# Packed pair layout for the interaction Gram matrix, with a predicated merge, a three-deep staging ring and a re-ordered tile schedule

A Trainium2 kernel in raw Bass, reviewed for correctness before it was run.

## The reference

~~~python
import numpy as np
import jax
import jax.numpy as jnp
def _softmax(x, axis=-1):
    return jax.nn.softmax(x, axis=axis)
def _gelu(x):
    return jax.nn.gelu(x, approximate=True)
def _silu(x):
    return jax.nn.silu(x)
def _sigmoid(x):
    return jax.nn.sigmoid(x)
def _layernorm(x, axis=-1, eps=1e-05):
    m = jnp.mean(x, axis=axis, keepdims=True)
    v = jnp.var(x, axis=axis, keepdims=True)
    return (x - m) / jnp.sqrt(v + eps)
def _scatter_add(tgt, idx, src, axis=0):
    return tgt.at[idx].add(src)
def _segment_sum(src, seg, n):
    return jax.ops.segment_sum(src, seg, n)
kernel_name = 'mk_dlrm_tower_d1_rec_r8_313ef2'
def setup_inputs(seed: int=0):
    np.random.seed(seed)
    _w = jnp.asarray
    def _rec_inputs():
        import jax
        import jax.numpy as jnp
        _tk = jax.random.key(seed)
        ids = jnp.stack([jax.random.randint(jax.random.fold_in(_tk, 200 + f), (512,), 0, v, jnp.int32) for f, v in enumerate([1000, 125000, 1000, 1250, 1000, 1250, 1000, 12500, 12500, 1250, 1000, 12500, 1000, 12500, 1250, 1000, 1000, 1000, 1000, 1000, 12500, 1000, 12500, 1000, 1250, 1250])], axis=1)
        tbl_0 = 0.05 * jax.random.normal(jax.random.fold_in(_tk, 500 + 0), (1000, 128), jnp.float32)
        tbl_1 = 0.05 * jax.random.normal(jax.random.fold_in(_tk, 500 + 1), (125000, 128), jnp.float32)
        tbl_2 = 0.05 * jax.random.normal(jax.random.fold_in(_tk, 500 + 2), (1000, 128), jnp.float32)
        tbl_3 = 0.05 * jax.random.normal(jax.random.fold_in(_tk, 500 + 3), (1250, 128), jnp.float32)
        tbl_4 = 0.05 * jax.random.normal(jax.random.fold_in(_tk, 500 + 4), (1000, 128), jnp.float32)
        tbl_5 = 0.05 * jax.random.normal(jax.random.fold_in(_tk, 500 + 5), (1250, 128), jnp.float32)
        tbl_6 = 0.05 * jax.random.normal(jax.random.fold_in(_tk, 500 + 6), (1000, 128), jnp.float32)
        tbl_7 = 0.05 * jax.random.normal(jax.random.fold_in(_tk, 500 + 7), (12500, 128), jnp.float32)
        tbl_8 = 0.05 * jax.random.normal(jax.random.fold_in(_tk, 500 + 8), (12500, 128), jnp.float32)
        tbl_9 = 0.05 * jax.random.normal(jax.random.fold_in(_tk, 500 + 9), (1250, 128), jnp.float32)
        tbl_10 = 0.05 * jax.random.normal(jax.random.fold_in(_tk, 500 + 10), (1000, 128), jnp.float32)
        tbl_11 = 0.05 * jax.random.normal(jax.random.fold_in(_tk, 500 + 11), (12500, 128), jnp.float32)
        tbl_12 = 0.05 * jax.random.normal(jax.random.fold_in(_tk, 500 + 12), (1000, 128), jnp.float32)
        tbl_13 = 0.05 * jax.random.normal(jax.random.fold_in(_tk, 500 + 13), (12500, 128), jnp.float32)
        tbl_14 = 0.05 * jax.random.normal(jax.random.fold_in(_tk, 500 + 14), (1250, 128), jnp.float32)
        tbl_15 = 0.05 * jax.random.normal(jax.random.fold_in(_tk, 500 + 15), (1000, 128), jnp.float32)
        tbl_16 = 0.05 * jax.random.normal(jax.random.fold_in(_tk, 500 + 16), (1000, 128), jnp.float32)
        tbl_17 = 0.05 * jax.random.normal(jax.random.fold_in(_tk, 500 + 17), (1000, 128), jnp.float32)
        tbl_18 = 0.05 * jax.random.normal(jax.random.fold_in(_tk, 500 + 18), (1000, 128), jnp.float32)
        tbl_19 = 0.05 * jax.random.normal(jax.random.fold_in(_tk, 500 + 19), (1000, 128), jnp.float32)
        tbl_20 = 0.05 * jax.random.normal(jax.random.fold_in(_tk, 500 + 20), (12500, 128), jnp.float32)
        tbl_21 = 0.05 * jax.random.normal(jax.random.fold_in(_tk, 500 + 21), (1000, 128), jnp.float32)
        tbl_22 = 0.05 * jax.random.normal(jax.random.fold_in(_tk, 500 + 22), (12500, 128), jnp.float32)
        tbl_23 = 0.05 * jax.random.normal(jax.random.fold_in(_tk, 500 + 23), (1000, 128), jnp.float32)
        tbl_24 = 0.05 * jax.random.normal(jax.random.fold_in(_tk, 500 + 24), (1250, 128), jnp.float32)
        tbl_25 = 0.05 * jax.random.normal(jax.random.fold_in(_tk, 500 + 25), (1250, 128), jnp.float32)
        _rk = jax.random.fold_in(_tk, 7)
        r_dense_features = -0.000520686 + 1.00062 * jax.random.normal(jax.random.fold_in(_rk, 101), (512, 128), jnp.float32)
        W_top1 = 0.0405887 * jax.random.normal(jax.random.fold_in(_tk, 801), (607, 512), jnp.float32)
        W_top2 = 0.0441942 * jax.random.normal(jax.random.fold_in(_tk, 802), (512, 256), jnp.float32)
        W_top3 = 0.0625 * jax.random.normal(jax.random.fold_in(_tk, 803), (256, 1), jnp.float32)
        b_top1 = jnp.zeros((512,), jnp.float32)
        b_top2 = jnp.zeros((256,), jnp.float32)
        return (r_dense_features, ids, tbl_0, tbl_1, tbl_2, tbl_3, tbl_4, tbl_5, tbl_6, tbl_7, tbl_8, tbl_9, tbl_10, tbl_11, tbl_12, tbl_13, tbl_14, tbl_15, tbl_16, tbl_17, tbl_18, tbl_19, tbl_20, tbl_21, tbl_22, tbl_23, tbl_24, tbl_25, W_top1, b_top1, W_top2, b_top2, W_top3)
    r_dense_features, ids, tbl_0, tbl_1, tbl_2, tbl_3, tbl_4, tbl_5, tbl_6, tbl_7, tbl_8, tbl_9, tbl_10, tbl_11, tbl_12, tbl_13, tbl_14, tbl_15, tbl_16, tbl_17, tbl_18, tbl_19, tbl_20, tbl_21, tbl_22, tbl_23, tbl_24, tbl_25, W_top1, b_top1, W_top2, b_top2, W_top3 = _rec_inputs()
    def _L0_rec_setup():
        import jax, jax.numpy as jnp
        import numpy as np
        NUM_SPARSE = 26
        EMBED_DIM = 128
        BATCH = 2048
        key = jax.random.key(seed)
        k1, k2 = jax.random.split(key)
        dense_features = jax.random.normal(k1, (BATCH, EMBED_DIM), dtype=jnp.float32)
        sparse_features = jax.random.normal(k2, (BATCH, NUM_SPARSE, EMBED_DIM), dtype=jnp.float32)
        return {'dense_features': dense_features, 'sparse_features': sparse_features}
    _L0_rec_all = _L0_rec_setup()
    _L0_rec_in = {k: v for k, v in _L0_rec_all.items() if k in ()}
    del _L0_rec_all
    return {'r_dense_features': r_dense_features, 'ids': ids, 'tbl_0': tbl_0, 'tbl_1': tbl_1, 'tbl_2': tbl_2, 'tbl_3': tbl_3, 'tbl_4': tbl_4, 'tbl_5': tbl_5, 'tbl_6': tbl_6, 'tbl_7': tbl_7, 'tbl_8': tbl_8, 'tbl_9': tbl_9, 'tbl_10': tbl_10, 'tbl_11': tbl_11, 'tbl_12': tbl_12, 'tbl_13': tbl_13, 'tbl_14': tbl_14, 'tbl_15': tbl_15, 'tbl_16': tbl_16, 'tbl_17': tbl_17, 'tbl_18': tbl_18, 'tbl_19': tbl_19, 'tbl_20': tbl_20, 'tbl_21': tbl_21, 'tbl_22': tbl_22, 'tbl_23': tbl_23, 'tbl_24': tbl_24, 'tbl_25': tbl_25, 'W_top1': W_top1, 'b_top1': b_top1, 'W_top2': W_top2, 'b_top2': b_top2, 'W_top3': W_top3}
def reference(r_dense_features, ids, tbl_0, tbl_1, tbl_2, tbl_3, tbl_4, tbl_5, tbl_6, tbl_7, tbl_8, tbl_9, tbl_10, tbl_11, tbl_12, tbl_13, tbl_14, tbl_15, tbl_16, tbl_17, tbl_18, tbl_19, tbl_20, tbl_21, tbl_22, tbl_23, tbl_24, tbl_25, W_top1, b_top1, W_top2, b_top2, W_top3):
    import jax
    import jax.numpy as jnp
    def _L0_rec_ref(dense_features, sparse_features):
        import jax, jax.numpy as jnp
        import numpy as np
        NUM_SPARSE = 26
        EMBED_DIM = 128
        BATCH = 2048
        F = NUM_SPARSE + 1
        combined = jnp.concatenate([dense_features[:, None, :], sparse_features], axis=1)
        interactions = jnp.einsum('bfd,bgd->bfg', combined, combined)
        iu, ju = jnp.triu_indices(F, k=1)
        interactions_flat = interactions[:, iu, ju]
        return jnp.concatenate([dense_features, interactions_flat], axis=1)
    e = jnp.stack([tbl_0[ids[:, 0]], tbl_1[ids[:, 1]], tbl_2[ids[:, 2]], tbl_3[ids[:, 3]], tbl_4[ids[:, 4]], tbl_5[ids[:, 5]], tbl_6[ids[:, 6]], tbl_7[ids[:, 7]], tbl_8[ids[:, 8]], tbl_9[ids[:, 9]], tbl_10[ids[:, 10]], tbl_11[ids[:, 11]], tbl_12[ids[:, 12]], tbl_13[ids[:, 13]], tbl_14[ids[:, 14]], tbl_15[ids[:, 15]], tbl_16[ids[:, 16]], tbl_17[ids[:, 17]], tbl_18[ids[:, 18]], tbl_19[ids[:, 19]], tbl_20[ids[:, 20]], tbl_21[ids[:, 21]], tbl_22[ids[:, 22]], tbl_23[ids[:, 23]], tbl_24[ids[:, 24]], tbl_25[ids[:, 25]]], axis=1)
    z = _L0_rec_ref(r_dense_features, e)
    z = z.reshape(z.shape[0], -1)
    h = jnp.concatenate([z, r_dense_features], axis=1)
    h = jnp.maximum(h @ W_top1 + b_top1, 0.0)
    h = jnp.maximum(h @ W_top2 + b_top2, 0.0)
    y = h @ W_top3
    return y
_drawn_inputs = setup_inputs
def setup_inputs(seed=0):
    import zlib
    import numpy as np
    out = dict(_drawn_inputs(seed))
    spreads = {'b_top1': (0.0, 0.1), 'b_top2': (0.0, 0.1)}
    factors = {}
    for name, (base, spread) in spreads.items():
        noise = np.random.default_rng([zlib.crc32(name.encode()), seed]).standard_normal(out[name].shape)
        drawn = base * np.exp(spread * noise) if base else spread * noise
        out[name] = jnp.asarray(drawn.astype(out[name].dtype))
    for name, factor in factors.items():
        out[name] = (out[name] * factor).astype(out[name].dtype)
    return out
~~~

## The kernel before

This version passed the check below.

~~~python
import concourse.bass as bass
from concourse import mybir
from contextlib import ExitStack
P = 128
BATCH, D = 512, 128
TABLES = 26
TILES = BATCH // P
FEATURES = TABLES + 1
SLOTS = 32
H1, H2 = 512, 256
ONEHOT_TABLES = (0, 2, 4, 6, 10, 12)
GATHERED_TABLES = tuple(f for f in range(TABLES) if f not in ONEHOT_TABLES)
SLOT_TABLE = ONEHOT_TABLES + GATHERED_TABLES
N_ONEHOT, N_GATHERED = len(ONEHOT_TABLES), len(GATHERED_TABLES)
TABLE_ROWS = 1024
ROW_BLOCKS = TABLE_ROWS // P
TURN = 4
TURNS = -(-N_GATHERED // TURN)
COLUMNS = FEATURES - 1
LOW, HIGH = slice(0, 64), slice(64, 128)
QUADS = 4
CHUNKS = 4
GROUPS = P // QUADS // CHUNKS
K_TILES = -(-COLUMNS // QUADS)
PAIR_ROWS = COLUMNS
GRAM_ROWS = (QUADS - 1) * SLOTS + PAIR_ROWS
SPLIT_RING = 2
WIDE = ROW_BLOCKS * D
W_STAGES = -(-K_TILES * H1 // WIDE)
STAGES = N_ONEHOT + W_STAGES + 1
def columns_of(j):
    return len(range(j, COLUMNS, QUADS))
def schedule():
    steps = [("ids", 0), ("dense",)]
    for i in range(N_ONEHOT):
        if i + 1 < N_ONEHOT:
            steps.append(("ids", i + 1))
        steps.append(("onehot", i))
    steps += [("split_w", n) for n in range(W_STAGES + 1)]
    steps += [("turn", 0, q) for q in range(TURNS)]
    for t in range(TILES):
        ahead = [("turn", t + 1, q) for q in range(TURNS)] if t + 1 < TILES else []
        steps += [("gram", t, c) for c in range(CHUNKS)]
        for own in (("layer1", t), ("turn_h1", t), ("layer2", t), ("layer3", t)):
            if ahead:
                steps.append(ahead.pop(0))
            steps.append(own)
        steps += ahead
    return steps
STEPS = schedule()
RING = [s for s in STEPS if s[0] in ("dense", "ids", "onehot", "turn", "turn_h1")]
def drained_by(step):
    if step[0] == "turn" and step[2] % 2 == 1:
        return "vector"
    return "scalar"
def drains(step):
    upto = RING[: RING.index(step) + 1]
    return sum(drained_by(s) == drained_by(step) for s in upto)
def dlrm_tower(nc, dense, ids, ids_rows, tables, onehot_tables, w1_dense, w1_pairs, w2, w3, b1, b2,
               identity, row_numbers, row_pick, out):
    f32, f32r, f16, i32 = (mybir.dt.float32, mybir.dt.float32r, mybir.dt.float16, mybir.dt.int32)
    ALU = mybir.AluOpType
    ACT = mybir.ActivationFunctionType
    ctx = ExitStack()
    with ctx:
        def sb(name, shape, dt):
            return ctx.enter_context(nc.sbuf_tensor(name, shape, dt))
        def psum(name, shape):
            return ctx.enter_context(nc.psum_tensor(name, shape, f32))
        def sem(name):
            return ctx.enter_context(nc.semaphore(name))
        ids_sb = sb("ids_sb", [P, TILES, TABLES], i32)
        ids_int = sb("ids_int", [N_ONEHOT, BATCH], i32)
        ids_half = sb("ids_half", [N_ONEHOT, BATCH], f16)
        pick = sb("pick", [N_ONEHOT, N_ONEHOT, P], f16)
        ident = sb("ident", [P, P], f32)
        row_no = sb("row_no", [P, ROW_BLOCKS], f32)
        rows = sb("rows", [P, 2, N_GATHERED, D], f32)
        staged = sb("staged", [P, SPLIT_RING, WIDE], f32)
        table_hi = sb("table_hi", [P, SPLIT_RING, ROW_BLOCKS, D], f32r)
        table_lo = sb("table_lo", [P, SPLIT_RING, ROW_BLOCKS, D], f32r)
        ids_bc = sb("ids_bc", [P, 2, BATCH], f16)
        onehot = sb("onehot", [P, 2, ROW_BLOCKS, BATCH], f32r)
        eT = sb("eT", [P, BATCH, SLOTS], f32)
        denseT = sb("denseT", [P, TILES, QUADS, P // QUADS], f32)
        pairs = sb("pairs", [P, K_TILES, QUADS, P // QUADS], f32)
        denseT_hi = sb("denseT_hi", [P, TILES, P], f32r)
        denseT_lo = sb("denseT_lo", [P, TILES, P], f32r)
        pairs_hi = sb("pairs_hi", [P, K_TILES, QUADS, P // QUADS], f32r)
        pairs_lo = sb("pairs_lo", [P, K_TILES, QUADS, P // QUADS], f32r)
        wd = sb("wd", [P, H1], f32)
        w1_hi = sb("w1_hi", [P, K_TILES + 1, H1], f32r)
        w1_lo = sb("w1_lo", [P, K_TILES + 1, H1], f32r)
        w2_sb = sb("w2_sb", [P, H1 // P, H2], f32)
        w3_sb = sb("w3_sb", [P, H2 // P], f32)
        b1_sb = sb("b1_sb", [P, H1 // P], f32)
        b2_sb = sb("b2_sb", [P, H2 // P], f32)
        h1_rows = sb("h1_rows", [P, H1], f32)
        dense_sb = h1_rows[:].rearrange("p (t d) -> p t d", t=TILES)
        h1 = sb("h1", [P, H1 // P, P], f32)
        h2 = sb("h2", [P, H2 // P, P], f32)
        y = ids_int[0:1, :].bitcast(f32)
        ring = [psum(f"ring{n}", [P, 512]) for n in range(2)]
        gram = psum("gram", [P, 2, GROUPS, P])
        h1_ps = psum("h1_ps", [P, H1])
        h2_ps = psum("h2_ps", [P, 512])
        y_ps = h2_ps[0:1, H2:H2 + P]
        ids_landed = sem("ids_landed")
        id_rows_landed = sem("id_rows_landed")
        dense_landed = sem("dense_landed")
        stage_landed = [sem(f"stage_landed{n}") for n in range(SPLIT_RING)]
        mlp_landed = sem("mlp_landed")
        rows_landed = [[sem(f"rows_landed{t}_{q}") for q in range(TURNS)] for t in range(TILES)]
        out_written = sem("out_written")
        cleared = sem("cleared")
        ids_half_ready = sem("ids_half_ready")
        hi_ready = sem("hi_ready")
        lo_ready = sem("lo_ready")
        onehot_ready = sem("onehot_ready")
        wd_ready = sem("wd_ready")
        ring_filled = sem("ring_filled")
        drained = {"scalar": sem("drained_scalar"), "vector": sem("drained_vector")}
        dense_copied = sem("dense_copied")
        dense_lo_ready = sem("dense_lo_ready")
        gram_filled = sem("gram_filled")
        pairs_scalar = sem("pairs_scalar")
        pairs_vector = sem("pairs_vector")
        pairs_hi_ready = sem("pairs_hi_ready")
        pairs_lo_ready = sem("pairs_lo_ready")
        h1_filled = sem("h1_filled")
        h1_copied = sem("h1_copied")
        h2_filled = sem("h2_filled")
        h2_scalar = sem("h2_scalar")
        h2_vector = sem("h2_vector")
        y_filled = sem("y_filled")
        y_ready = sem("y_ready")
        block = ctx.enter_context(nc.Block())
        def tile(t):
            return slice(t * P, (t + 1) * P)
        def turned(q):
            return range(q * TURN, min((q + 1) * TURN, N_GATHERED))
        def drain_target(step):
            if step[0] == "dense":
                return eT[:, :, 0]
            if step[0] == "onehot":
                return eT[:, :, 1 + step[1]]
            _, t, q = step
            slot = 1 + N_ONEHOT + q * TURN
            n = len(turned(q))
            return eT[:, tile(t), slot:slot + n].rearrange("p b f -> p f b")
        def drain_source(step):
            bank = ring[RING.index(step) % 2]
            if step[0] == "turn":
                n = len(turned(step[2]))
                return bank[:, 0:n * P].rearrange("p (f b) -> p f b", f=n)
            return bank[:, 0:BATCH]
        def groups(c):
            return slice(c * GROUPS, (c + 1) * GROUPS)
        def pairs_parts(c, s, j):
            n = columns_of(j)
            first = s * COLUMNS + j
            src = gram[SLOTS * s:SLOTS * s + PAIR_ROWS, c % 2, :, first:first + QUADS * (n - 1) + 1:QUADS]
            return pairs[SLOTS * j:SLOTS * j + PAIR_ROWS, 0:n, s, groups(c)], src.rearrange("p g k -> p k g")
        def chunk_of(part, c):
            return part[:, :, :, groups(c)]
        def stage_parts(n):
            slot = n % SPLIT_RING
            if n < N_ONEHOT:
                return (staged[:, slot].rearrange("p (k d) -> p k d", d=D), table_hi[:, slot], table_lo[:, slot])
            if n == STAGES - 1:
                return wd[:], w1_hi[:, K_TILES], w1_lo[:, K_TILES]
            k = slice((n - N_ONEHOT) * (WIDE // H1), min((n - N_ONEHOT + 1) * (WIDE // H1), K_TILES))
            size = k.stop - k.start
            return (staged[:, slot, 0:size * H1].rearrange("p (k m) -> p k m", m=H1), w1_hi[:, k], w1_lo[:, k])
        def stage_source(n):
            if n < N_ONEHOT:
                return onehot_tables[n]
            if n == STAGES - 1:
                return w1_dense
            at = (n - N_ONEHOT) * WIDE
            return w1_pairs[:, at:min(at + WIDE, K_TILES * H1)]
        @block.sync
        def _(sp):
            sp.dma_start(ids_sb[:], ids.rearrange("(t p) f -> p t f", p=P)).then_inc(ids_landed, 16)
            sp.dma_start(ids_int[:], ids_rows).then_inc(id_rows_landed, 16)
            sp.dma_start(pick[:], row_pick).then_inc(id_rows_landed, 16)
            sp.dma_start(row_no[:], row_numbers).then_inc(id_rows_landed, 16)
            for n in range(STAGES):
                if n >= SPLIT_RING:
                    sp.wait_ge(lo_ready, n - SPLIT_RING + 1)
                source = stage_source(n)
                sp.dma_start(staged[:, n % SPLIT_RING, 0:source.shape[1]], source).then_inc(stage_landed[n % SPLIT_RING], 16)
                if n == 0:
                    sp.dma_start(dense_sb, dense.rearrange("(t p) d -> p t d", p=P)).then_inc(dense_landed, 16)
                    sp.dma_start(ident[:], identity).then_inc(dense_landed, 16)
            sp.dma_start(w2_sb[:], w2).then_inc(mlp_landed, 16)
            sp.dma_start(w3_sb[:], w3).then_inc(mlp_landed, 16)
            sp.dma_start(b1_sb[:], b1).then_inc(mlp_landed, 16)
            sp.dma_start(b2_sb[:], b2).then_inc(mlp_landed, 16)
            sp.wait_ge(y_ready, TILES)
            sp.dma_start(out, y).then_inc(out_written, 16)
            sp.wait_ge(out_written, 16)
        @block.gpsimd
        def _(pool):
            pool.wait_ge(ids_landed, 16)
            for t in range(TILES):
                for g, f in enumerate(GATHERED_TABLES):
                    if t >= 2 and g % TURN == 0:
                        pool.wait_ge(ring_filled, RING.index(("turn", t - 2, g // TURN)) + 1)
                    nc.gpsimd.indirect_dma_start(
                        rows[:, t % 2, g, :], None, tables[f],
                        bass.IndirectOffsetOnAxis(ap=ids_sb[:, t, f:f + 1], axis=0),
                    ).then_inc(rows_landed[t][g // TURN], 16)
        @block.tensor
        def _(pe):
            def take_bank(step):
                n = RING.index(step)
                if n >= 2:
                    pe.wait_ge(drained[drained_by(RING[n - 2])], drains(RING[n - 2]))
                return ring[n % 2]
            for step in STEPS:
                kind = step[0]
                if kind == "dense":
                    bank = take_bank(step)
                    pe.wait_ge(dense_landed, 32)
                    for t in range(TILES):
                        last = nc.tensor.transpose(bank[:, tile(t)], dense_sb[:, t, :], ident[:])
                    last.then_inc(ring_filled, 1)
                elif kind == "ids":
                    i = step[1]
                    bank = take_bank(step)
                    if i == 0:
                        pe.wait_ge(ids_half_ready, 1)
                    nc.tensor.matmul(bank[:], pick[:, i, :], ids_half[:], start=True, stop=True).then_inc(ring_filled, 1)
                elif kind == "onehot":
                    i = step[1]
                    bank = take_bank(step)
                    for n, (part, ready) in enumerate(((table_hi, hi_ready), (table_lo, lo_ready))):
                        pe.wait_ge(ready, i + 1)
                        for k in range(ROW_BLOCKS):
                            if n == 0:
                                pe.wait_ge(onehot_ready, i * ROW_BLOCKS + k + 1)
                            last = nc.tensor.matmul(bank[:], part[:, i % SPLIT_RING, k, :], onehot[:, i % 2, k, :],
                                                    start=(k == 0 and n == 0), stop=(k == ROW_BLOCKS - 1 and n == 1))
                    last.then_inc(ring_filled, 1)
                elif kind == "turn":
                    _, t, q = step
                    bank = take_bank(step)
                    if q == 0 and t == 0:
                        pe.wait_ge(dense_landed, 32)
                    pe.wait_ge(rows_landed[t][q], 16 * len(turned(q)))
                    for n, g in enumerate(turned(q)):
                        last = nc.tensor.transpose(bank[:, n * P:(n + 1) * P], rows[:, t % 2, g, :], ident[:])
                    last.then_inc(ring_filled, 1)
                elif kind == "gram":
                    _, t, c = step
                    if c == 0:
                        pe.wait_ge(cleared, 2)
                        for who in ("scalar", "vector"):
                            slots = [s for s in RING if s[0] in ("dense", "onehot") or s[:2] == ("turn", t)]
                            pe.wait_ge(drained[who], max(drains(s) for s in slots if drained_by(s) == who))
                    chunk = CHUNKS * t + c
                    if chunk >= 2:
                        pe.wait_ge(pairs_scalar, chunk - 1)
                        pe.wait_ge(pairs_vector, chunk - 1)
                    for g in range(GROUPS):
                        b = t * P + (c * GROUPS + g) * QUADS
                        last = nc.tensor.matmul(
                            gram[0:GRAM_ROWS, c % 2, g, 0:QUADS * COLUMNS],
                            eT[:, b:b + QUADS, :].rearrange("p b f -> p (b f)")[:, 0:GRAM_ROWS],
                            eT[:, b:b + QUADS, 1:FEATURES], start=True, stop=True)
                    last.then_inc(gram_filled, 1)
                elif kind == "layer1":
                    t = step[1]
                    if t == 0:
                        pe.wait_ge(lo_ready, STAGES)
                        pe.wait_ge(dense_lo_ready, 1)
                    else:
                        pe.wait_ge(h1_copied, t)
                    pe.wait_ge(pairs_lo_ready, CHUNKS * (t + 1))
                    k_tiles = [(denseT_hi[:, t], denseT_lo[:, t])]
                    k_tiles += [(pairs_hi[:, k].rearrange("p s g -> p (s g)"), pairs_lo[:, k].rearrange("p s g -> p (s g)"))
                                for k in range(K_TILES)]
                    for n, (high, low) in enumerate(k_tiles):
                        k = (n - 1) % (K_TILES + 1)
                        nc.tensor.matmul(h1_ps[:], high, w1_hi[:, k], start=(n == 0), stop=False)
                        nc.tensor.matmul(h1_ps[:], high, w1_lo[:, k], start=False, stop=False)
                        last = nc.tensor.matmul(h1_ps[:], low, w1_hi[:, k], start=False, stop=(n == K_TILES))
                    last.then_inc(h1_filled, 1)
                elif kind == "turn_h1":
                    t = step[1]
                    bank = take_bank(step)
                    pe.wait_ge(h1_copied, t + 1)
                    for m in range(H1 // P):
                        last = nc.tensor.transpose(bank[:, tile(m)], h1_rows[:, tile(m)], ident[:])
                    last.then_inc(ring_filled, 1)
                elif kind == "layer2":
                    t = step[1]
                    if t == 0:
                        pe.wait_ge(mlp_landed, 64)
                    pe.wait_ge(drained["scalar"], drains(("turn_h1", t)))
                    if t >= 1:
                        pe.wait_ge(h2_scalar, t)
                        pe.wait_ge(h2_vector, t)
                        pe.wait_ge(y_ready, t)
                    for m in range(H2 // P):
                        for k in range(H1 // P):
                            last = nc.tensor.matmul(h2_ps[:, tile(m)], w2_sb[:, k, tile(m)], h1[:, k, :],
                                                    start=(k == 0), stop=(k == H1 // P - 1))
                    last.then_inc(h2_filled, 1)
                elif kind == "layer3":
                    t = step[1]
                    pe.wait_ge(h2_scalar, t + 1)
                    pe.wait_ge(h2_vector, t + 1)
                    for k in range(H2 // P):
                        last = nc.tensor.matmul(y_ps, w3_sb[:, k:k + 1], h2[:, k, :],
                                                start=(k == 0), stop=(k == H2 // P - 1))
                    last.then_inc(y_filled, 1)
        @block.scalar
        def _(act):
            def split_high(n):
                if n == STAGES - 1:
                    act.wait_ge(wd_ready, 1)
                else:
                    act.wait_ge(stage_landed[n % SPLIT_RING], 16 * (n // SPLIT_RING + 1))
                if SPLIT_RING <= n < N_ONEHOT:
                    act.wait_ge(ring_filled, RING.index(("onehot", n - SPLIT_RING)) + 1)
                whole, high, _ = stage_parts(n)
                nc.scalar.activation(high, whole, ACT.Copy).then_inc(hi_ready, 1)
            for step in STEPS:
                kind = step[0]
                if kind == "ids":
                    i = step[1]
                    act.wait_ge(ring_filled, RING.index(step) + 1)
                    if i >= 2:
                        act.wait_ge(onehot_ready, (i - 1) * ROW_BLOCKS)
                    nc.scalar.activation(ids_bc[:, i % 2, :], drain_source(step), ACT.Copy).then_inc(drained["scalar"], 1)
                    split_high(i)
                elif kind == "split_w":
                    split_high(N_ONEHOT + step[1])
                elif kind == "dense":
                    act.wait_ge(ring_filled, RING.index(step) + 1)
                    nc.scalar.activation(
                        denseT[:], drain_source(step).rearrange("p (t g s) -> p t s g", t=TILES, s=QUADS),
                        ACT.Copy).then_inc(dense_copied, 1)
                    nc.scalar.activation(drain_target(step), drain_source(step), ACT.Copy).then_inc(drained["scalar"], 1)
                    act.wait_ge(dense_copied, 1)
                    nc.scalar.activation(denseT_hi[:], denseT[:].rearrange("p t s g -> p t (s g)"),
                                         ACT.Copy).then_inc(dense_copied, 1)
                elif kind in ("onehot", "turn") and drained_by(step) == "scalar":
                    act.wait_ge(ring_filled, RING.index(step) + 1)
                    nc.scalar.activation(drain_target(step), drain_source(step), ACT.Copy).then_inc(drained["scalar"], 1)
                elif kind == "gram":
                    _, t, c = step
                    chunk = CHUNKS * t + c
                    act.wait_ge(gram_filled, chunk + 1)
                    if t >= 1 and c == 0:
                        act.wait_ge(pairs_lo_ready, CHUNKS * t)
                    if chunk == 0:
                        act.wait_ge(cleared, 2)
                    for s in (0, 1):
                        for j in range(QUADS):
                            to, of = pairs_parts(c, s, j)
                            last = nc.scalar.activation(to, of, ACT.Copy)
                    last.then_inc(pairs_scalar, 1)
                    act.wait_ge(pairs_scalar, chunk + 1)
                    act.wait_ge(pairs_vector, chunk + 1)
                    if t >= 1 and c == 0:
                        act.wait_ge(h1_filled, t)
                    nc.scalar.activation(chunk_of(pairs_hi, c), chunk_of(pairs, c), ACT.Copy).then_inc(pairs_hi_ready, 1)
                elif kind == "turn_h1":
                    t = step[1]
                    if t == 0:
                        act.wait_ge(mlp_landed, 64)
                    else:
                        act.wait_ge(h2_filled, t)
                    act.wait_ge(ring_filled, RING.index(step) + 1)
                    for m in range(H1 // P):
                        last = nc.scalar.activation(h1[:, m, :], ring[RING.index(step) % 2][:, tile(m)], ACT.Relu,
                                                    bias=b1_sb[:, m:m + 1])
                    last.then_inc(drained["scalar"], 1)
                elif kind == "layer2":
                    t = step[1]
                    act.wait_ge(h2_filled, t + 1)
                    if t >= 1:
                        act.wait_ge(y_filled, t)
                    for m in range(H2 // P):
                        last = nc.scalar.activation(h2[LOW, m, :], h2_ps[LOW, tile(m)], ACT.Relu, bias=b2_sb[LOW, m:m + 1])
                    last.then_inc(h2_scalar, 1)
                elif kind == "layer3":
                    t = step[1]
                    act.wait_ge(y_filled, t + 1)
                    nc.scalar.activation(y[:, tile(t)].rearrange("p (g s) -> p s g", s=QUADS),
                                         y_ps.rearrange("p (s g) -> p s g", s=QUADS), ACT.Copy).then_inc(y_ready, 1)
        @block.vector
        def _(dve):
            nc.vector.memset(eT[:, :, FEATURES:SLOTS], 0.0).then_inc(cleared, 1)
            nc.vector.memset(pairs[:], 0.0).then_inc(cleared, 1)
            dve.wait_ge(id_rows_landed, 48)
            nc.vector.tensor_copy(ids_half[:], ids_int[:]).then_inc(ids_half_ready, 1)
            def split_low(n):
                if n == STAGES - 1:
                    dve.wait_ge(stage_landed[n % SPLIT_RING], 16 * (n // SPLIT_RING + 1))
                    nc.vector.tensor_tensor(wd[:], staged[:, n % SPLIT_RING, 0:H1], staged[:, n % SPLIT_RING, H1:2 * H1],
                                            ALU.add).then_inc(wd_ready, 1)
                dve.wait_ge(hi_ready, n + 1)
                if SPLIT_RING <= n < N_ONEHOT:
                    dve.wait_ge(ring_filled, RING.index(("onehot", n - SPLIT_RING)) + 1)
                whole, high, low = stage_parts(n)
                nc.vector.tensor_tensor(low, whole, high.bitcast(f32), ALU.subtract).then_inc(lo_ready, 1)
            for step in STEPS:
                kind = step[0]
                if kind == "ids":
                    i = step[1]
                    dve.wait_ge(drained["scalar"], drains(step))
                    if i >= 2:
                        dve.wait_ge(ring_filled, RING.index(("onehot", i - 2)) + 1)
                    for k in range(ROW_BLOCKS):
                        nc.vector.tensor_scalar(onehot[:, i % 2, k, :], ids_bc[:, i % 2, :], row_no[:, k:k + 1], None,
                                                ALU.is_equal).then_inc(onehot_ready, 1)
                    split_low(i)
                elif kind == "split_w":
                    split_low(N_ONEHOT + step[1])
                    if step[1] == 0:
                        dve.wait_ge(dense_copied, 2)
                        nc.vector.tensor_tensor(denseT_lo[:], denseT[:].rearrange("p t s g -> p t (s g)"),
                                                denseT_hi[:].bitcast(f32), ALU.subtract).then_inc(dense_lo_ready, 1)
                elif kind == "turn" and drained_by(step) == "vector":
                    dve.wait_ge(ring_filled, RING.index(step) + 1)
                    nc.vector.tensor_copy(drain_target(step), drain_source(step)).then_inc(drained["vector"], 1)
                elif kind == "gram":
                    _, t, c = step
                    chunk = CHUNKS * t + c
                    dve.wait_ge(gram_filled, chunk + 1)
                    if t >= 1 and c == 0:
                        dve.wait_ge(pairs_lo_ready, CHUNKS * t)
                    if chunk == 0:
                        dve.wait_ge(cleared, 2)
                    for s in (2, 3):
                        for j in range(QUADS):
                            to, of = pairs_parts(c, s, j)
                            last = nc.vector.tensor_copy(to, of)
                    last.then_inc(pairs_vector, 1)
                    dve.wait_ge(pairs_hi_ready, chunk + 1)
                    if t >= 1 and c == 0:
                        dve.wait_ge(h1_filled, t)
                    nc.vector.tensor_tensor(chunk_of(pairs_lo, c), chunk_of(pairs, c), chunk_of(pairs_hi, c).bitcast(f32),
                                            ALU.subtract).then_inc(pairs_lo_ready, 1)
                elif kind == "layer1":
                    t = step[1]
                    dve.wait_ge(h1_filled, t + 1)
                    if t >= 1:
                        dve.wait_ge(ring_filled, RING.index(("turn_h1", t - 1)) + 1)
                    nc.vector.tensor_copy(h1_rows[:], h1_ps[:]).then_inc(h1_copied, 1)
                elif kind == "layer2":
                    t = step[1]
                    dve.wait_ge(h2_filled, t + 1)
                    if t >= 1:
                        dve.wait_ge(y_filled, t)
                    for m in range(H2 // P):
                        last = nc.vector.tensor_scalar(h2[HIGH, m, :], h2_ps[HIGH, tile(m)], b2_sb[HIGH, m:m + 1], 0.0,
                                                       ALU.add, ALU.max)
                    last.then_inc(h2_vector, 1)
def layouts(inputs):
    import numpy as np
    def array(name):
        return np.ascontiguousarray(inputs[name])
    w1 = array("W_top1")
    w1_pairs = np.zeros((QUADS, SLOTS, K_TILES, H1), w1.dtype)
    feature = [0] + [1 + f for f in SLOT_TABLE]
    first = {}
    row = D
    for f in range(FEATURES):
        for g in range(f + 1, FEATURES):
            first[f, g] = row
            row += 1
    for c in range(1, FEATURES):
        for r in range(c):
            a, b = sorted((feature[r], feature[c]))
            w1_pairs[(c - 1) % QUADS, r, (c - 1) // QUADS] = w1[first[a, b]]
    onehot_tables = np.zeros((N_ONEHOT, TABLE_ROWS, D), w1.dtype)
    for i, f in enumerate(ONEHOT_TABLES):
        table = array(f"tbl_{f}")
        onehot_tables[i, :len(table)] = table
    ids = array("ids")
    out = {
        "dense": array("r_dense_features"),
        "ids": ids,
        "ids_rows": np.ascontiguousarray(ids.T[list(ONEHOT_TABLES)]),
        "onehot_tables": onehot_tables.reshape(N_ONEHOT, P, WIDE),
        "w1_dense": np.concatenate([w1[:D], w1[row:row + D]], axis=1),
        "w1_pairs": w1_pairs.reshape(P, K_TILES * H1),
        "w2": np.ascontiguousarray(array("W_top2").reshape(H1 // P, P, H2).transpose(1, 0, 2)),
        "w3": np.ascontiguousarray(array("W_top3").reshape(H2 // P, P).T),
        "b1": np.ascontiguousarray(array("b_top1").reshape(H1 // P, P).T),
        "b2": np.ascontiguousarray(array("b_top2").reshape(H2 // P, P).T),
        "identity": np.eye(P, dtype=np.float32),
        "row_numbers": np.arange(TABLE_ROWS, dtype=np.float32).reshape(P, ROW_BLOCKS),
        "row_pick": np.repeat(np.eye(N_ONEHOT, dtype=np.float16)[:, :, None], P, axis=2),
    }
    for f in GATHERED_TABLES:
        out[f"tbl_{f}"] = array(f"tbl_{f}")
    return out
def kernel(**inputs):
    import numpy as np
    import concourse.bacc as bacc
    from concourse.bass_utils import run_bass_kernel_spmd
    nc = bacc.Bacc("TRN2", target_bir_lowering=False, num_devices=1)
    arrays, aps = {}, {}
    for name, a in layouts(inputs).items():
        arrays[f"in_{name}"] = a
        aps[name] = nc.dram_tensor(f"in_{name}", a.shape, mybir.dt.from_np(a.dtype), kind="ExternalInput").ap()
    out = nc.dram_tensor("out", (1, BATCH), mybir.dt.float32, kind="ExternalOutput").ap()
    tables = {f: aps.pop(f"tbl_{f}") for f in GATHERED_TABLES}
    dlrm_tower(nc, tables=tables, out=out, **aps)
    result = run_bass_kernel_spmd(nc, [arrays], core_ids=[0])
    return result.results[0]["out"].reshape(BATCH, 1)
~~~

## The change

The change cuts the contraction of the first layer. Instead of one column per feature with half of each column unused, it folds the upper triangle of the 27 by 27 Gram matrix into 14 packed columns, so `K_TILES` drops from 7 to 4. Each packed column is loaded as two candidates, A (column i) and B (column i + 13), and a constant mask merges them with `copy_predicated`. The schedule moves the later layers of tile t−1 between the Gram chunks of tile t, the weight staging ring grows to three slots, and the clear of the `eT` padding moves to GpSimd.

~~~diff
--- before.py
+++ after.py
@@ -15,38 +15,55 @@
 TABLE_ROWS = 1024
 ROW_BLOCKS = TABLE_ROWS // P
 TURN = 4
 TURNS = -(-N_GATHERED // TURN)
-COLUMNS = FEATURES - 1
+SPAN = FEATURES // 2
+PACKED = SPAN + 1
 LOW, HIGH = slice(0, 64), slice(64, 128)
 QUADS = 4
 CHUNKS = 4
 GROUPS = P // QUADS // CHUNKS
-K_TILES = -(-COLUMNS // QUADS)
-PAIR_ROWS = COLUMNS
-GRAM_ROWS = (QUADS - 1) * SLOTS + PAIR_ROWS
+K_TILES = -(-PACKED // QUADS)
+GRAM_ROWS = (QUADS - 1) * SLOTS + FEATURES
+A, B = 0, 1
+STAGE_RING = 3
 SPLIT_RING = 2
 WIDE = ROW_BLOCKS * D
 W_STAGES = -(-K_TILES * H1 // WIDE)
+TURNS_BEFORE_LAYER1 = 3
 STAGES = N_ONEHOT + W_STAGES + 1
-def columns_of(j):
-    return len(range(j, COLUMNS, QUADS))
+def packed_in(j):
+    return len(range(j, PACKED, QUADS))
+def from_b(i, r):
+    return i <= r < i + SPAN
+def packed_pair(i, r):
+    if from_b(i, r):
+        return r, i + SPAN
+    if i < SPAN and r != i + SPAN:
+        return r, i
+    return None
 def schedule():
     steps = [("ids", 0), ("dense",)]
     for i in range(N_ONEHOT):
         if i + 1 < N_ONEHOT:
             steps.append(("ids", i + 1))
         steps.append(("onehot", i))
-    steps += [("split_w", n) for n in range(W_STAGES + 1)]
-    steps += [("turn", 0, q) for q in range(TURNS)]
+    for q in range(TURNS):
+        steps.append(("turn", 0, q))
+        if q < W_STAGES + 1:
+            steps.append(("split_w", q))
     for t in range(TILES):
+        before = [("turn_h1", t - 1), ("layer2", t - 1), ("layer3", t - 1)] if t >= 1 else []
         ahead = [("turn", t + 1, q) for q in range(TURNS)] if t + 1 < TILES else []
-        steps += [("gram", t, c) for c in range(CHUNKS)]
-        for own in (("layer1", t), ("turn_h1", t), ("layer2", t), ("layer3", t)):
-            if ahead:
-                steps.append(ahead.pop(0))
-            steps.append(own)
-        steps += ahead
+        steps.append(("gram", t, 0))
+        for c in range(1, CHUNKS):
+            steps.append(("gram", t, c))
+            if before:
+                steps.append(before.pop(0))
+        steps += ahead[:TURNS_BEFORE_LAYER1]
+        steps.append(("layer1", t))
+        steps += ahead[TURNS_BEFORE_LAYER1:]
+    steps += [("turn_h1", TILES - 1), ("layer2", TILES - 1), ("layer3", TILES - 1)]
     return steps
 STEPS = schedule()
 RING = [s for s in STEPS if s[0] in ("dense", "ids", "onehot", "turn", "turn_h1")]
 def drained_by(step):
@@ -56,9 +73,9 @@
 def drains(step):
     upto = RING[: RING.index(step) + 1]
     return sum(drained_by(s) == drained_by(step) for s in upto)
 def dlrm_tower(nc, dense, ids, ids_rows, tables, onehot_tables, w1_dense, w1_pairs, w2, w3, b1, b2,
-               identity, row_numbers, row_pick, out):
+               identity, row_numbers, row_pick, packed_from_b, out):
     f32, f32r, f16, i32 = (mybir.dt.float32, mybir.dt.float32r, mybir.dt.float16, mybir.dt.int32)
     ALU = mybir.AluOpType
     ACT = mybir.ActivationFunctionType
     ctx = ExitStack()
@@ -75,16 +92,17 @@
         pick = sb("pick", [N_ONEHOT, N_ONEHOT, P], f16)
         ident = sb("ident", [P, P], f32)
         row_no = sb("row_no", [P, ROW_BLOCKS], f32)
         rows = sb("rows", [P, 2, N_GATHERED, D], f32)
-        staged = sb("staged", [P, SPLIT_RING, WIDE], f32)
+        staged = sb("staged", [P, STAGE_RING, WIDE], f32)
         table_hi = sb("table_hi", [P, SPLIT_RING, ROW_BLOCKS, D], f32r)
         table_lo = sb("table_lo", [P, SPLIT_RING, ROW_BLOCKS, D], f32r)
         ids_bc = sb("ids_bc", [P, 2, BATCH], f16)
         onehot = sb("onehot", [P, 2, ROW_BLOCKS, BATCH], f32r)
         eT = sb("eT", [P, BATCH, SLOTS], f32)
         denseT = sb("denseT", [P, TILES, QUADS, P // QUADS], f32)
-        pairs = sb("pairs", [P, K_TILES, QUADS, P // QUADS], f32)
+        pairs = sb("pairs", [P, 2, K_TILES, QUADS, P // QUADS], f32)
+        b_mask = sb("b_mask", [P, K_TILES, P // CHUNKS], i32)
         denseT_hi = sb("denseT_hi", [P, TILES, P], f32r)
         denseT_lo = sb("denseT_lo", [P, TILES, P], f32r)
         pairs_hi = sb("pairs_hi", [P, K_TILES, QUADS, P // QUADS], f32r)
         pairs_lo = sb("pairs_lo", [P, K_TILES, QUADS, P // QUADS], f32r)
@@ -107,9 +125,10 @@
         y_ps = h2_ps[0:1, H2:H2 + P]
         ids_landed = sem("ids_landed")
         id_rows_landed = sem("id_rows_landed")
         dense_landed = sem("dense_landed")
-        stage_landed = [sem(f"stage_landed{n}") for n in range(SPLIT_RING)]
+        stage_landed = [sem(f"stage_landed{n}") for n in range(STAGE_RING)]
+        mask_landed = sem("mask_landed")
         mlp_landed = sem("mlp_landed")
         rows_landed = [[sem(f"rows_landed{t}_{q}") for q in range(TURNS)] for t in range(TILES)]
         out_written = sem("out_written")
         cleared = sem("cleared")
@@ -124,8 +143,9 @@
         dense_lo_ready = sem("dense_lo_ready")
         gram_filled = sem("gram_filled")
         pairs_scalar = sem("pairs_scalar")
         pairs_vector = sem("pairs_vector")
+        pairs_merged = sem("pairs_merged")
         pairs_hi_ready = sem("pairs_hi_ready")
         pairs_lo_ready = sem("pairs_lo_ready")
         h1_filled = sem("h1_filled")
         h1_copied = sem("h1_copied")
@@ -156,23 +176,25 @@
             return bank[:, 0:BATCH]
         def groups(c):
             return slice(c * GROUPS, (c + 1) * GROUPS)
         def pairs_parts(c, s, j):
-            n = columns_of(j)
-            first = s * COLUMNS + j
-            src = gram[SLOTS * s:SLOTS * s + PAIR_ROWS, c % 2, :, first:first + QUADS * (n - 1) + 1:QUADS]
-            return pairs[SLOTS * j:SLOTS * j + PAIR_ROWS, 0:n, s, groups(c)], src.rearrange("p g k -> p k g")
+            n = packed_in(j)
+            block = gram[SLOTS * s:SLOTS * s + FEATURES, c % 2, :, s * FEATURES + j:s * FEATURES + j + SPAN + QUADS * (n - 1) + 1]
+            src = bass.AP(tensor=block.tensor, offset=block.offset,
+                          ap=[block.ap[0], [SPAN, 2], [QUADS, n], [P, GROUPS]])
+            return pairs[SLOTS * j:SLOTS * j + FEATURES, :, 0:n, s, groups(c)], src
         def chunk_of(part, c):
             return part[:, :, :, groups(c)]
         def stage_parts(n):
             slot = n % SPLIT_RING
+            stage = n % STAGE_RING
             if n < N_ONEHOT:
-                return (staged[:, slot].rearrange("p (k d) -> p k d", d=D), table_hi[:, slot], table_lo[:, slot])
+                return (staged[:, stage].rearrange("p (k d) -> p k d", d=D), table_hi[:, slot], table_lo[:, slot])
             if n == STAGES - 1:
                 return wd[:], w1_hi[:, K_TILES], w1_lo[:, K_TILES]
             k = slice((n - N_ONEHOT) * (WIDE // H1), min((n - N_ONEHOT + 1) * (WIDE // H1), K_TILES))
             size = k.stop - k.start
-            return (staged[:, slot, 0:size * H1].rearrange("p (k m) -> p k m", m=H1), w1_hi[:, k], w1_lo[:, k])
+            return (staged[:, stage, 0:size * H1].rearrange("p (k m) -> p k m", m=H1), w1_hi[:, k], w1_lo[:, k])
         def stage_source(n):
             if n < N_ONEHOT:
                 return onehot_tables[n]
             if n == STAGES - 1:
@@ -185,15 +207,16 @@
             sp.dma_start(ids_int[:], ids_rows).then_inc(id_rows_landed, 16)
             sp.dma_start(pick[:], row_pick).then_inc(id_rows_landed, 16)
             sp.dma_start(row_no[:], row_numbers).then_inc(id_rows_landed, 16)
             for n in range(STAGES):
-                if n >= SPLIT_RING:
-                    sp.wait_ge(lo_ready, n - SPLIT_RING + 1)
+                if n >= STAGE_RING:
+                    sp.wait_ge(lo_ready, n - STAGE_RING + 1)
                 source = stage_source(n)
-                sp.dma_start(staged[:, n % SPLIT_RING, 0:source.shape[1]], source).then_inc(stage_landed[n % SPLIT_RING], 16)
+                sp.dma_start(staged[:, n % STAGE_RING, 0:source.shape[1]], source).then_inc(stage_landed[n % STAGE_RING], 16)
                 if n == 0:
                     sp.dma_start(dense_sb, dense.rearrange("(t p) d -> p t d", p=P)).then_inc(dense_landed, 16)
                     sp.dma_start(ident[:], identity).then_inc(dense_landed, 16)
+            sp.dma_start(b_mask[:], packed_from_b).then_inc(mask_landed, 16)
             sp.dma_start(w2_sb[:], w2).then_inc(mlp_landed, 16)
             sp.dma_start(w3_sb[:], w3).then_inc(mlp_landed, 16)
             sp.dma_start(b1_sb[:], b1).then_inc(mlp_landed, 16)
             sp.dma_start(b2_sb[:], b2).then_inc(mlp_landed, 16)
@@ -201,8 +224,9 @@
             sp.dma_start(out, y).then_inc(out_written, 16)
             sp.wait_ge(out_written, 16)
         @block.gpsimd
         def _(pool):
+            nc.gpsimd.memset(eT[:, :, FEATURES:SLOTS], 0.0).then_inc(cleared, 1)
             pool.wait_ge(ids_landed, 16)
             for t in range(TILES):
                 for g, f in enumerate(GATHERED_TABLES):
                     if t >= 2 and g % TURN == 0:
@@ -265,24 +289,25 @@
                         pe.wait_ge(pairs_vector, chunk - 1)
                     for g in range(GROUPS):
                         b = t * P + (c * GROUPS + g) * QUADS
                         last = nc.tensor.matmul(
-                            gram[0:GRAM_ROWS, c % 2, g, 0:QUADS * COLUMNS],
+                            gram[0:GRAM_ROWS, c % 2, g, 0:QUADS * FEATURES],
                             eT[:, b:b + QUADS, :].rearrange("p b f -> p (b f)")[:, 0:GRAM_ROWS],
-                            eT[:, b:b + QUADS, 1:FEATURES], start=True, stop=True)
+                            eT[:, b:b + QUADS, 0:FEATURES], start=True, stop=True)
                     last.then_inc(gram_filled, 1)
                 elif kind == "layer1":
                     t = step[1]
                     if t == 0:
                         pe.wait_ge(lo_ready, STAGES)
                         pe.wait_ge(dense_lo_ready, 1)
                     else:
                         pe.wait_ge(h1_copied, t)
-                    pe.wait_ge(pairs_lo_ready, CHUNKS * (t + 1))
                     k_tiles = [(denseT_hi[:, t], denseT_lo[:, t])]
                     k_tiles += [(pairs_hi[:, k].rearrange("p s g -> p (s g)"), pairs_lo[:, k].rearrange("p s g -> p (s g)"))
                                 for k in range(K_TILES)]
                     for n, (high, low) in enumerate(k_tiles):
+                        if n == 1:
+                            pe.wait_ge(pairs_lo_ready, CHUNKS * (t + 1))
                         k = (n - 1) % (K_TILES + 1)
                         nc.tensor.matmul(h1_ps[:], high, w1_hi[:, k], start=(n == 0), stop=False)
                         nc.tensor.matmul(h1_ps[:], high, w1_lo[:, k], start=False, stop=False)
                         last = nc.tensor.matmul(h1_ps[:], low, w1_hi[:, k], start=False, stop=(n == K_TILES))
@@ -321,9 +346,9 @@
             def split_high(n):
                 if n == STAGES - 1:
                     act.wait_ge(wd_ready, 1)
                 else:
-                    act.wait_ge(stage_landed[n % SPLIT_RING], 16 * (n // SPLIT_RING + 1))
+                    act.wait_ge(stage_landed[n % STAGE_RING], 16 * (n // STAGE_RING + 1))
                 if SPLIT_RING <= n < N_ONEHOT:
                     act.wait_ge(ring_filled, RING.index(("onehot", n - SPLIT_RING)) + 1)
                 whole, high, _ = stage_parts(n)
                 nc.scalar.activation(high, whole, ACT.Copy).then_inc(hi_ready, 1)
@@ -362,13 +387,12 @@
                         for j in range(QUADS):
                             to, of = pairs_parts(c, s, j)
                             last = nc.scalar.activation(to, of, ACT.Copy)
                     last.then_inc(pairs_scalar, 1)
-                    act.wait_ge(pairs_scalar, chunk + 1)
-                    act.wait_ge(pairs_vector, chunk + 1)
+                    act.wait_ge(pairs_merged, chunk + 1)
                     if t >= 1 and c == 0:
                         act.wait_ge(h1_filled, t)
-                    nc.scalar.activation(chunk_of(pairs_hi, c), chunk_of(pairs, c), ACT.Copy).then_inc(pairs_hi_ready, 1)
+                    nc.scalar.activation(chunk_of(pairs_hi, c), chunk_of(pairs[:, A], c), ACT.Copy).then_inc(pairs_hi_ready, 1)
                 elif kind == "turn_h1":
                     t = step[1]
                     if t == 0:
                         act.wait_ge(mlp_landed, 64)
@@ -393,16 +417,15 @@
                     nc.scalar.activation(y[:, tile(t)].rearrange("p (g s) -> p s g", s=QUADS),
                                          y_ps.rearrange("p (s g) -> p s g", s=QUADS), ACT.Copy).then_inc(y_ready, 1)
         @block.vector
         def _(dve):
-            nc.vector.memset(eT[:, :, FEATURES:SLOTS], 0.0).then_inc(cleared, 1)
             nc.vector.memset(pairs[:], 0.0).then_inc(cleared, 1)
             dve.wait_ge(id_rows_landed, 48)
             nc.vector.tensor_copy(ids_half[:], ids_int[:]).then_inc(ids_half_ready, 1)
             def split_low(n):
                 if n == STAGES - 1:
-                    dve.wait_ge(stage_landed[n % SPLIT_RING], 16 * (n // SPLIT_RING + 1))
-                    nc.vector.tensor_tensor(wd[:], staged[:, n % SPLIT_RING, 0:H1], staged[:, n % SPLIT_RING, H1:2 * H1],
+                    dve.wait_ge(stage_landed[n % STAGE_RING], 16 * (n // STAGE_RING + 1))
+                    nc.vector.tensor_tensor(wd[:], staged[:, n % STAGE_RING, 0:H1], staged[:, n % STAGE_RING, H1:2 * H1],
                                             ALU.add).then_inc(wd_ready, 1)
                 dve.wait_ge(hi_ready, n + 1)
                 if SPLIT_RING <= n < N_ONEHOT:
                     dve.wait_ge(ring_filled, RING.index(("onehot", n - SPLIT_RING)) + 1)
@@ -440,12 +463,18 @@
                         for j in range(QUADS):
                             to, of = pairs_parts(c, s, j)
                             last = nc.vector.tensor_copy(to, of)
                     last.then_inc(pairs_vector, 1)
+                    if chunk == 0:
+                        dve.wait_ge(mask_landed, 16)
+                    dve.wait_ge(pairs_scalar, chunk + 1)
+                    dve.wait_ge(pairs_vector, chunk + 1)
+                    nc.vector.copy_predicated(chunk_of(pairs[:, A], c), b_mask[:].rearrange("p k (s g) -> p k s g", s=QUADS),
+                                              chunk_of(pairs[:, B], c)).then_inc(pairs_merged, 1)
                     dve.wait_ge(pairs_hi_ready, chunk + 1)
                     if t >= 1 and c == 0:
                         dve.wait_ge(h1_filled, t)
-                    nc.vector.tensor_tensor(chunk_of(pairs_lo, c), chunk_of(pairs, c), chunk_of(pairs_hi, c).bitcast(f32),
+                    nc.vector.tensor_tensor(chunk_of(pairs_lo, c), chunk_of(pairs[:, A], c), chunk_of(pairs_hi, c).bitcast(f32),
                                             ALU.subtract).then_inc(pairs_lo_ready, 1)
                 elif kind == "layer1":
                     t = step[1]
                     dve.wait_ge(h1_filled, t + 1)
@@ -473,12 +502,15 @@
     for f in range(FEATURES):
         for g in range(f + 1, FEATURES):
             first[f, g] = row
             row += 1
-    for c in range(1, FEATURES):
-        for r in range(c):
-            a, b = sorted((feature[r], feature[c]))
-            w1_pairs[(c - 1) % QUADS, r, (c - 1) // QUADS] = w1[first[a, b]]
+    mask = np.zeros((QUADS, SLOTS, K_TILES), np.int32)
+    for i in range(PACKED):
+        for r in range(FEATURES):
+            at = i % QUADS, r, i // QUADS
+            mask[at] = from_b(i, r)
+            if packed_pair(i, r):
+                w1_pairs[at] = w1[first[tuple(sorted(feature[slot] for slot in packed_pair(i, r)))]]
     onehot_tables = np.zeros((N_ONEHOT, TABLE_ROWS, D), w1.dtype)
     for i, f in enumerate(ONEHOT_TABLES):
         table = array(f"tbl_{f}")
         onehot_tables[i, :len(table)] = table
@@ -495,8 +527,9 @@
         "b1": np.ascontiguousarray(array("b_top1").reshape(H1 // P, P).T),
         "b2": np.ascontiguousarray(array("b_top2").reshape(H2 // P, P).T),
         "identity": np.eye(P, dtype=np.float32),
         "row_numbers": np.arange(TABLE_ROWS, dtype=np.float32).reshape(P, ROW_BLOCKS),
+        "packed_from_b": np.repeat(mask.reshape(P, K_TILES, 1), P // CHUNKS, axis=2),
         "row_pick": np.repeat(np.eye(N_ONEHOT, dtype=np.float16)[:, :, None], P, axis=2),
     }
     for f in GATHERED_TABLES:
         out[f"tbl_{f}"] = array(f"tbl_{f}")
~~~

## The check

The check is the build for the chip, then a run in the instruction-level simulator with its race detector on. The run must end, and the outputs must be finite and agree with the reference within bounds. The ways it can end:

A. it passes
B. a data race: two accesses to the same memory (SBUF, PSUM or DRAM) that nothing orders, a PSUM bank conflict among them
C. a semaphore race: a wait that different increments can meet, or an increment or clear that is not ordered with a wait and can change what the wait sees
D. deadlock or hang: instructions wait on each other for ever, whether the build finds the cycle, the simulator stops, or the run times out
E. NaN or inf turns up in an output or on the way
F. wrong values: finite, but they differ from the reference by more than the check allows
G. a read of memory that was never written or still holds another tile's data, or an access out of bounds
H. the build refuses the kernel: no space, an operand or instruction that the hardware rules do not allow, or a check of the builder such as low-precision accumulation
I. the chip stops the program with an error

## The review, before the run

**Packing.** With `SPAN`=13 and `PACKED`=14, `from_b(i, r)` covers r in [i, i+12] and pairs r with i+13. That is every pair whose larger slot is at least 13 and whose distance is 1 to 13. Side A with i<13 gives r<i (every pair inside slots 0..12) and r>i+13 (every distance above 13). `r != i + SPAN` drops the one duplicate. All 351 pairs appear once. Other positions keep zero weight over finite data. The mask, `w1_pairs` and `pairs` all use partition 32·(i%4)+r and k=i//4.

**Hand-built pattern.** `pairs_parts` reads `[SPAN, 2], [QUADS, n], [P, GROUPS]` from offset s·27+j. `packed_in` gives n=4,4,3,3. The highest column is 3·27+1+13+12=107, and the matmul writes columns 0..107. Rows end at 96+27=123=`GRAM_ROWS`. The partition step comes from `block.ap[0]`. Source and destination are both [27, 2, n, 8].

**PSUM.** Each g takes 108 of 128 columns, four to a bank, so no matmul crosses a bank. ScalarE reads quadrants 0 and 1 while VectorE reads 2 and 3. PE re-enters a half only after `pairs_scalar` and `pairs_vector` reach chunk−1. All eight banks remain in use with unchanged shapes.

**Merge chain.** VectorE waits for `pairs_scalar` and `pairs_vector` at chunk+1 before `copy_predicated`. `pairs_merged` releases ScalarE's high part, and `pairs_hi_ready` releases the low part. For the next tile, both writers wait on `pairs_lo_ready >= CHUNKS * t`, which follows every read of A and B. `pairs[:]` is fully cleared first, so padding rows and i=14, 15 are zero. `mask_landed` is waited on at chunk 0.

**`cleared`.** It now has one increment from GpSimd and one from VectorE. Every wait asks for 2, the full sum, so neither increment alone can satisfy it. The GpSimd memset is no longer ordered before the drains into `eT`, but slots 27..31 are disjoint from slots 0..26. The earlier passing version already let ScalarE and VectorE write interleaved `eT` slots without an order between them.

**Staging ring.** There are nine stages over three slots. Stage n waits `lo_ready >= n-2`, meaning stage n−3 has been split by both engines. Slot 2 serves stages 2, 5 and 8, and the last wait is 16·(8//3+1)=48. `table_hi` and `table_lo` keep their two-slot guards.

**Schedule.** Ring indices run 0..36. `turn_h1` sits at 23, 29, 35 and 36, and each bank waits for the drain of n−2. Drain counts follow `STEPS` order on each engine. PE issues `layer1(t-1)` before `gram(t,0)`, so the `h1_filled` waits resolve. `turn_h1(t-1)` precedes `layer1(t)`, protecting `h1_rows`. `h1_copied` guards `h1_ps`; `y_ready`, `h2_scalar` and `h2_vector` guard `h2_ps`. A walk of tiles 0, 1 and 3 on PE, ScalarE and VectorE found no cycle. ScalarE's stage-8 wait on `wd_ready` is fed by VectorE without waiting on ScalarE first.

**Delayed wait in `layer1`.** Only the dense tile (n=0) runs before `pairs_lo_ready`. It reads `w1_hi[:, 4]`, already covered by `lo_ready >= STAGES`. Accumulation flags are unchanged.

**Space and numerics.** SBUF needs about 201.7 KB per partition, less than before and under the roughly 208 KiB the Trainium skill's SBUF page calls usable. The high/low split arithmetic is unchanged, with fewer zero terms.

**Least trusted place:** the `copy_predicated` call. Its argument order (out, mask, data) and its int32 mask cannot be confirmed from the code. The operands match in shape ([128, 4, 4, 8]) and all start at partition 0. They use the same three free dimensions as the existing `tensor_tensor` on these chunks.

Chances: A 85%, B 3%, C 2%, D 2%, E 1%, F 2%, G 1%, H 4%, I 0%.

Forecast: A

## The result

The version passed the check.

## Which parts matter

Each of these was run through the same check:

- the change without its part at lines 285 to 397 (from `k = (n - 1) % (K_TILES + 1)`) of the kernel before: was refused by the build ("IndexError: slice (Some(0), Some(8), None) for dimension 3 is out of range [0, 4] for [128, 2, 4, 4, 32] /   line 548, in kernel: dlrm_tower(nc, tables=tables, out=out, **aps) /   line 342, in dlrm_tower: @block.scalar")

## Why

The pass confirms the whole. The one run with a part left out decides a narrow point, so the rest of this explanation rests on the code.

**What the left-out part shows.** The part began at `k = (n - 1) % (K_TILES + 1)`, and without it the build refused the kernel: "slice (Some(0), Some(8), None) for dimension 3 is out of range [0, 4] for [128, 2, 4, 4, 32]", raised under `@block.scalar`. `pairs` had gained an A/B dimension. ScalarE still called `chunk_of(pairs, c)`, whose fourth index `groups(c)` then fell on the four-wide `QUADS` dimension. With `chunk_of(pairs[:, A], c)` the ranks agree. By the line range, the same part also held the new `pairs_merged` wait, ScalarE's `STAGE_RING` indexing, the new place of the `pairs_lo_ready` wait (the removal of the old one lies before the range) and the removal of VectorE's `eT` memset. The build stopped first, so none of these was tested by itself.

**Packing.** The Gram matrix has 351 pairs. Side B holds 14·13 = 182 of them. Side A holds 78 with r < i and 91 with r > i + 13. The sum is 351, so each pair gets one weight row. The test `r != i + SPAN` removes 13 repeats, one for each i below 13. Without it those 13 pairs would count twice and give finite wrong values (not run). Mask and weights use the same `at = i % QUADS, r, i // QUADS`, which matches the place where `pairs_parts` writes.

**The hand-built pattern.** `ap=[block.ap[0], [SPAN, 2], [QUADS, n], [P, GROUPS]]` keeps the partition step in dim 0. Its largest column is 81 + 1 + 13 + 12 = 107, the last one the matmul writes. A larger n for j = 2 or 3 would read a neighbouring block or unwritten columns (not run).

**The merge.** VectorE waits for `pairs_scalar` and `pairs_vector` at `chunk + 1`, then runs `copy_predicated(...).then_inc(pairs_merged, 1)`. ScalarE reads side A only after `act.wait_ge(pairs_merged, chunk + 1)`. VectorE's subtract follows `pairs_hi_ready`. The next tile overwrites both sides only after `pairs_lo_ready >= CHUNKS * t`. If ScalarE had kept the two older waits, its read would be unordered with the merge (not run).

**The clears.** GpSimd and VectorE each add one to `cleared`, and every waiter asks for 2. Had VectorE's `eT` memset stayed as well, there would be three increments. VectorE's two could then release the waiters before GpSimd finished (not run).

**Staging.** Stage n enters its slot after `lo_ready >= n - 2`, so stage n − 3 has been split. The target `16 * (n // STAGE_RING + 1)` counts the loads of that slot alone: three per slot over nine stages, 48 at most. Had ScalarE kept `SPLIT_RING` there, its stage 6 would ask `stage_landed[0]` for 64, which never comes (not run).

**Schedule.** In code order `layer1(t-1)` precedes `gram(t, 0)`, so the `h1_filled` waits can be met. `h1_rows` is protected by `dve.wait_ge(ring_filled, RING.index(("turn_h1", t - 1)) + 1)`.

**Not settled.** No run isolates `pairs_merged`, the mask wait, the move of the clear, the deeper ring or the new step order. That the argument order and int32 mask of `copy_predicated` are right is inferred from the pass of the whole.

## On a chip

The Trainium skill's PSUM page reports that ScalarE and VectorE reading different quadrants of one bank ran clean on trn2, which covers the split of `gram` between `s in (0, 1)` and `s in (2, 3)`. Nothing shown settles whether float32r products on the chip have the precision the high/low split relies on, or whether the new order is faster.

## The review in hindsight

The forecast was right. Two steps carried it. One was the full count of pairs: "All 351 pairs appear once", backed by the ranges of sides A and B. The other was the merge chain followed from `pairs_scalar` and `pairs_vector` through `pairs_merged` to `pairs_lo_ready`. The column bound of 107 and the slot-2 target of 48 are also correct.

Some statements were looser than the code. "`r != i + SPAN` drops the one duplicate" is inexact: it drops 13, one per column below 13. "`turn_h1(t-1)` precedes `layer1(t)`, protecting `h1_rows`" gives step order as the protection, where the ordering is VectorE's wait on `ring_filled` for that `turn_h1`. The deadlock walk names tiles 0, 1 and 3. Tile 2 repeats the pattern of tile 1, but the review does not say so.

It named the `copy_predicated` call as least trusted because its argument order and its int32 mask could not be confirmed from the code. That was a fair place for doubt, and the pass is what closes it.

## What to carry to other kernels

When a buffer gains a dimension, find every helper that indexes it by position, on every engine. Here, in the run with a part left out, one engine left on the old rank stopped the build. When a merge step is put between producers and a consumer, check that the consumer waits on the merge itself and that the next overwrite waits on the last reader. For a hand-built access pattern, keep the partition step in dim 0 and work out the largest element reached, since the Trainium skill's SBUF page says later dims run on along the same partition.
